# A change to a kernel

A Trainium2 kernel in raw Bass. Each change is traced through the code before it is run; then its result is given, and at the end why.

## The inputs

From the reference program:

~~~python
kernel_name = 'mk_perceiver_d2_seqx_r4_5b85a5'
~~~

The reference program's inputs, by name, type and shape:

~~~text
x: float32 [64, 64, 256]
ctx_1024: float32 [64, 256, 256]
mask_BxS2_ik0: int32 [64, 256]
L0_xattn_Wq: float32 [256, 256]
L0_xattn_bq: float32 [256]
L0_xattn_Wk: float32 [256, 256]
L0_xattn_bk: float32 [256]
L0_xattn_Wv: float32 [256, 256]
L0_xattn_bv: float32 [256]
L0_xattn_Wo: float32 [256, 256]
L0_xattn_bo: float32 [256]
L0_attn_context: float32 [2, 512, 192]
L0_attn_Wq: float32 [256, 1024]
L0_attn_Wk: float32 [192, 1024]
L0_attn_Wv: float32 [192, 1024]
L0_attn_Wout: float32 [1024, 256]
L0_attn_bout: float32 [256]
L0_ffn_ew: float32 [6, 3]
L0_ffn_act_w: float32 [6]
L0_ffn_We: float32 [20, 256, 256]
L0_ffn_be: float32 [20, 256]
L0_ffn_Wq: float32 [6, 256, 256]
L0_ffn_Wk: float32 [6, 256, 256]
L0_ffn_Wv: float32 [6, 256, 256]
L0_ffn_Wo: float32 [6, 256, 256]
L0_ffn_ln_g: float32 [256]
L0_ffn_ln_b: float32 [256]
L1_attn_A: float32 [16]
L1_attn_W_b: float32 [16, 256]
L1_attn_b_b: float32 [16]
L1_attn_W_c: float32 [256, 16]
L1_attn_b_c: float32 [256]
L1_attn_D: float32 [256]
L1_attn_W_t: float32 [1, 256]
L1_attn_b_t: float32 [1]
L1_attn_W_o: float32 [256, 256]
L1_attn_b_o: float32 [256]
L1_ffn_W_fc: float32 [1024, 256]
L1_ffn_b_fc: float32 [1024]
L1_ffn_A_fc: float32 [16, 256]
L1_ffn_B_fc: float32 [1024, 16]
L1_ffn_W_proj: float32 [256, 1024]
L1_ffn_b_proj: float32 [256]
L1_ffn_A_proj: float32 [16, 1024]
L1_ffn_B_proj: float32 [256, 16]
~~~

## The kernel

This version passes the check below. Parts that the changes do not touch are left out, as marked.

~~~python
from contextlib import ExitStack
import concourse.bass as bass
from concourse import mybir
F32 = mybir.dt.float32
I32 = mybir.dt.int32
ALU = mybir.AluOpType
ACT = mybir.ActivationFunctionType
AX = mybir.AxisListType
RMAX = bass.bass_isa.ReduceOp.max
P = 128
B, S, D = 64, 64, 256
TOK = B * S
# ... lines 13 to 16 left out
NBLK = TOK // BLK
# ... lines 18 to 116 left out
def pairs(eng, step, peel=True):
    step(0, 0, True, False)
    step(1, 1, False, False)
    with eng.Fori(1, NBLK // 2 - 1) as i:
        for j in range(2):
            step(i * 2 + j, j, False, False)
    step(NBLK - 2, 0, False, False)
    step(NBLK - 1, 1, False, True)
def block_rows(x):
    return x.rearrange("(s p) d -> p s d", p=P)
class FfnWeights:
# ... lines 128 to 230 left out
    def vector_quantise(self, dve, bank, m):
# ... lines 232 to 237 left out
        dve.reciprocal(self.inv_scale[:, one], self.scale[:, one]).then_inc(self.quant_step, 1)
# ... lines 239 to 372 left out
def stage_masked_attention(nc, mem, const, front, common, x_in, ctx_in, mask_in, W_turned, b_columns, b_o):
    HEADS, DIM = 16, 16
    HALF_HEADS = P // DIM
    PAIRS = HEADS // 2
    KT = CTX // P
    UNITS = TOK // P
    STEPS = PAIRS
    PER_BATCH = STEPS // 2
    ROW, ROWS = 4, 2 * DIM
    GROUPS = 2 * DH
# ... lines 383 to 416 left out
    row_sum = mem.sb("row_sum", [P, 2, PAIRS])
    inv_sum = mem.sb("inv_sum", [P, 2, PAIRS])
# ... lines 419 to 451 left out
    exp_done = mem.sem("exp_done")
# ... lines 453 to 456 left out
    inv_ready = mem.sem("inv_ready")
# ... lines 458 to 461 left out
    y_ready = mem.sem("y_ready")
# ... lines 463 to 465 left out
    def units(eng, body):
        body(0, 0, True, False)
        body(1, 1, False, False)
        with eng.Fori(1, UNITS // 2 - 1) as i:
            for k in range(2):
                body(i * 2 + k, k, False, False)
        body(UNITS - 2, 0, False, False)
        body(UNITS - 1, 1, False, True)
# ... lines 474 to 479 left out
    def has_second(u):
        return not isinstance(u, int) or u + 2 < UNITS
# ... lines 482 to 484 left out
    def _(sp):
# ... lines 486 to 503 left out
        units(sp, load_unit)
    @block.gpsimd
    def _(pool):
# ... lines 507 to 530 left out
        def scale_probs(u, t):
            b, s = t // PER_BATCH, t % PER_BATCH
            pool.wait_ge(inv_ready, u * STEPS + t + 1)
            two = slice(s * 2, s * 2 + 2)
            pool.tensor_tensor(prob[:, b, two, :], prob[:, b, two, :], inv_sum[:, b, two].unsqueeze(2).to_broadcast([P, 2, CTX]), ALU.mult)\
# ... lines 536 to 568 left out
        units(pool, body)
    @block.tensor
    def _(pe):
# ... lines 572 to 599 left out
        def project_v(v_, b, behind_output):
            pe.wait_ge(k_copied, v_ * 2 + 2)
            if behind_output is not None:
                pe.wait_ge(y_ready, behind_output)
# ... lines 604 to 639 left out
        def attend(u, k, j):
            b, hf = j // DH, j % DH
            pe.wait_ge(turn_copied, u * STEPS + 2 * j + 2)
            if j == 0:
                pe.wait_ge(v_copied, u * 2 + 2)
            if hf == 0 and (b == 1 or positive(u)):
                pe.wait_ge(o_picked, u * 4 + b * 2)
            for kt in range(KT):
                for r in range(ROW):
                    p = hf * ROW + r
                    mm = pe.matmul(heads[r * ROWS:(r + 1) * ROWS, hf * P:(hf + 1) * P], v[:, k, b * KT + kt, p * ROWS:(p + 1) * ROWS],
                                   probT[:, b * PER_BATCH + p // 2, p % 2, kt, :], start=(kt == 0), stop=(kt == KT - 1))
            mm.then_inc(heads_ready, 1)
        def attend_batch(u, k, b):
            for j in range(b * DH, (b + 1) * DH):
                attend(u, k, j)
# ... lines 656 to 701 left out
        units(pe, body)
        attend_batch(UNITS - 1, 1, 1)
        pe.wait_ge(y_ready, UNITS - 1)
        project_o(UNITS - 1, 1)
    @block.scalar
    def _(act):
# ... lines 708 to 733 left out
        def exp(u, t):
            b, s = t // PER_BATCH, t % PER_BATCH
            act.wait_ge(min_found, u * STEPS + t + 1)
            for i in range(2):
                p = s * 2 + i
                ins = act.activation(prob[:, b, p, :], prob[:, b, p, :], ACT.Exp, bias=row_min[:, b, p:p + 1], scale=-1.0,
                                     accum_out=row_sum[:, b, p:p + 1])
            ins.then_inc(exp_done, 1)
# ... lines 742 to 785 left out
        units(act, body)
    @block.vector
    def _(dve):
# ... lines 789 to 846 left out
        def invert(u, t):
            b, s = t // PER_BATCH, t % PER_BATCH
            two = slice(s * 2, s * 2 + 2)
            dve.wait_ge(exp_done, u * STEPS + t + 1)
            dve.reciprocal(inv_sum[:, b, two], row_sum[:, b, two]).then_inc(inv_ready, 1)
        def finish(u, k):
            dve.wait_ge(bias_added, u + 1)
            dve.wait_ge(y_mm, u + 2)
            dve.tensor_tensor(x_of(u), ring[0][:, 0:D], x_of(u), ALU.add).then_inc(y_ready, 1)
        def body(u, k, first, last):
# ... lines 857 to 859 left out
            invert(u, 2)
# ... lines 861 to 864 left out
            invert(u, 3)
# ... lines 866 to 869 left out
            invert(u, 4)
# ... lines 871 to 874 left out
            invert(u, 5)
# ... lines 876 to 878 left out
            invert(u, 6)
            if not last:
                k_lo(u + 1, 1 - k, 1)
            invert(u, 7)
            pick(u, k, 0)
            if not first:
                finish(u - 1, 1 - k)
# ... lines 886 to 888 left out
            if not last:
                find_min(u + 1, 1 - k, 1)
                invert(u + 1, 0)
                find_min(u + 1, 1 - k, 2)
                find_min(u + 1, 1 - k, 3)
                invert(u + 1, 1)
            if isinstance(u, int):
                front.find_top(dve, u if u <= 1 else u - UNITS + 4)
# ... lines 897 to 916 left out
        invert(0, 0)
        find_min(0, 0, 2)
        find_min(0, 0, 3)
        invert(0, 1)
        units(dve, body)
        pick(UNITS - 1, 1, 1)
        finish(UNITS - 1, 1)
def stage_wide_attention(nc, mem, const, front, cell_front, x_out):
    CD, KEYS, HEADS, DIM = front.CD, front.KEYS, front.HEADS, front.DIM
# ... lines 926 to 928 left out
    UNITS = HEADS * NBLK
# ... lines 930 to 963 left out
    row_sum = mem.sb("row_sum", [P, 2, SUB])
    inv_sum = mem.sb("inv_sum", [P, 2, SUB])
# ... lines 966 to 1007 left out
    exp_done = mem.sem("exp_done")
    inv_ready = mem.sem("inv_ready")
# ... lines 1010 to 1019 left out
    y_ready = mem.sem("y_ready")
# ... lines 1021 to 1061 left out
    def _(sp):
# ... lines 1063 to 1070 left out
        def unit(pair, par, n, u_par, edge):
# ... lines 1072 to 1078 left out
            if h == HEADS - 1:
# ... lines 1080 to 1082 left out
                if n >= 2:
                    store(n - 2)
        def store(n):
            sp.wait_ge(y_added, n * 2 + ((HEADS - 1) * NBLK + 1) * 2)
            sp.dma_start(block_rows(x_out[n * BLK:(n + 1) * BLK, :]), x_all[:, n * SUB:(n + 1) * SUB, :]).then_inc(y_stored, 16)
# ... lines 1088 to 1090 left out
        for n in (NBLK - 2, NBLK - 1):
            store(n)
        sp.wait_ge(y_stored, 16 * NBLK)
    @block.gpsimd
    def _(pool):
# ... lines 1096 to 1124 left out
        with pool.Fori(NBLK, UNITS) as u:
# ... lines 1126 to 1128 left out
    def _(pe):
# ... lines 1130 to 1155 left out
        def attend(u, u_par, hf, par, part):
            if part == 0:
                for s in range(2):
                    for a in (HI, LO):
                        pe.wait_ge(turned[a][hf * 2 + s], u * 16 + 16)
                if not isinstance(u, int) or u >= 1:
                    pe.wait_ge(o_lo, u * 2 - 1 + hf)
            for k in range(KB // 2):
                kb = part * (KB // 2) + k
                for i, (a, b) in enumerate(PASSES):
                    mm = pe.matmul(pv_banks[hf][:, :], v[:, par, a, kb, :], probT[:, u_par, hf, :, b, kb, :],
                                   start=(kb == 0 and i == 0), stop=(kb == KB - 1 and i == 2))
            if part == 1:
                mm.then_inc(pv_ready, 1)
        def project_out(half, hf, par):
# ... lines 1171 to 1175 left out
            mm.then_inc(y_ready, 1)
# ... lines 1177 to 1180 left out
        def unit(pair, par, n, u_par, edge):
# ... lines 1182 to 1186 left out
            for s in range(SUB):
# ... lines 1188 to 1193 left out
                if s < 2 or edge != "last":
                    pe.wait_ge(exp_done, g + s + 1)
# ... lines 1196 to 1209 left out
                if s == 3:
                    attend(u, u_par, 0, par, 0)
                elif edge != "first":
                    hf, part = (s + 1) // 2, (s + 1) % 2
                    attend(u - 1, 1 - u_par, hf, before, part)
# ... lines 1215 to 1251 left out
        for hf, part in ((0, 1), (1, 0), (1, 1)):
            attend(UNITS - 1, 1, hf, 1, part)
        for hf in range(2):
            half = UNITS * 2 - 2 + hf
# ... lines 1256 to 1258 left out
    def _(act):
# ... lines 1260 to 1285 left out
        def exp(u, u_par, s):
# ... lines 1287 to 1290 left out
            act.activation(prob[:, s % 2, :], score[:, s % 2, :], ACT.Exp, bias=neg_max[:, s % 2:s % 2 + 1], scale=s_up[:, 0:1],
                           accum_out=row_sum[:, u_par, s:s + 1]).then_inc(exp_done, 1)
        def take_leading(u, s):
            g = u * SUB + s
            act.wait_ge(exp_done, g + 1)
# ... lines 1296 to 1351 left out
        for hf in range(2):
            output_hi(UNITS * 2 - 2 + hf, hf)
    @block.vector
    def _(dve):
# ... lines 1356 to 1377 left out
        def add_output(half, hf, n, u_par):
            dve.wait_ge(y_ready, half + 1)
            for s in range(hf * 2, hf * 2 + 2):
                x = x_all[:, rows(n * SUB + s, 1), :].rearrange("p s d -> p (s d)")
                ins = dve.scalar_tensor_tensor(x, misc_ps[:, s % 2 * D:(s % 2 + 1) * D], inv_sum[:, u_par, s:s + 1], x, ALU.mult, ALU.add)
# ... lines 1383 to 1389 left out
        def invert_sum(u, u_par, s):
            dve.wait_ge(exp_done, u * SUB + s + 1)
            dve.reciprocal(inv_sum[:, u_par, s:s + 1], row_sum[:, u_par, s:s + 1]).then_inc(inv_ready, 1)
# ... lines 1393 to 1444 left out
        def find_scales():
# ... lines 1446 to 1448 left out
            dve.reciprocal(down[:, :], up[:, :]).then_inc(scale_step, 1)
# ... lines 1450 to 1483 left out
        for hf in range(2):
            output_lo(UNITS * 2 - 2 + hf, hf)
            add_output(UNITS * 2 - 2 + hf, hf, NBLK - 1, 1)
def stage_cell(nc, mem, const, front, x_in, W_own, ln_g, ln_b, x_out):
    HEADS = 8
    DIM = D // HEADS
    ROW = HEADS // DH
    GROUPS = SUB * DH
# ... lines 1492 to 1527 left out
    row_sum = mem.sb("row_sum", [P, ROW, GROUPS])
    inv_sum = mem.sb("inv_sum", [P, ROW, GROUPS])
# ... lines 1530 to 1559 left out
    exp_done = mem.sem("exp_done")
    summed = mem.sem("summed")
    inv_ready = mem.sem("inv_ready")
# ... lines 1563 to 1565 left out
    y_ready = mem.sem("y_ready")
# ... lines 1567 to 1569 left out
    PAIRS = 3 * NODES
# ... lines 1571 to 1661 left out
    def _(pe):
# ... lines 1663 to 1757 left out
        def attend(X):
            for s in range(SUB):
                for b in range(2):
                    tok = slice(s * P + b * S, s * P + (b + 1) * S)
                    for hf in range(DH):
                        keys = slice(hf * S, (hf + 1) * S)
                        for r in range(ROW):
                            mm = pe.matmul(ring[hf][r * DIM:(r + 1) * DIM, tok], v[keys, X, s, b, r * DIM:(r + 1) * DIM],
                                           probT[keys, r, tok], start=True, stop=True)
                        if s == SUB - 1 and b == 1:
                            mm.then_inc(attended, 1)
# ... lines 1769 to 1801 left out
        def body(i, last):
            for c, X in slots():
# ... lines 1804 to 1810 left out
                attend(X)
# ... lines 1812 to 1851 left out
    def _(act):
# ... lines 1853 to 1889 left out
        def exp(a, r, X):
            act.wait_ge(subtracted, a * ROW + r + 1)
            act.activation(prob[:, X, r, :], prob[:, X, r, :], ACT.Exp, scale=SCALE).then_inc(exp_done, 1)
# ... lines 1893 to 1913 left out
        def store(i, X):
            act.wait_ge(y_ready, i * 2 + X + 1)
            act.dma_start(block_rows(x_out[rows((i * 2 + X) * BLK, BLK), :]), x_res[:, X]).then_inc(y_stored[X], 16)
        def body(i, last):
            for c, X in slots():
# ... lines 1919 to 1931 left out
                if final and X == 1:
                    store(i, 0)
# ... lines 1934 to 1953 left out
                if c == NODES - 1:
                    for pair in range(SUB // 2):
                        if pair == 0 and not (isinstance(i, int) and i == 0 and X == 0):
                            act.wait_ge(y_ready, i * 2 + X)
# ... lines 1958 to 1969 left out
                else:
# ... lines 1971 to 1975 left out
                    if not (final and X == 0):
                        store(i, X)
# ... lines 1978 to 1983 left out
    def _(dve):
# ... lines 1985 to 2036 left out
        def add_up(a, X, r):
            dve.wait_ge(exp_done, a * ROW + r + 1)
            dve.tensor_reduce(row_sum[:, r, :], groups(prob[:, X, r, :]), AX.X, ALU.add).then_inc(summed, 1)
        def invert_and_divide(a, X, part):
            some = slice(0, EARLY) if part == 0 else slice(EARLY, ROW)
            dve.wait_ge(summed, a * ROW + some.stop)
            dve.reciprocal(inv_sum[:, some, :], row_sum[:, some, :]).then_inc(inv_ready, 1)
            dve.wait_ge(inv_ready, a * 2 + part + 1)
            for r in range(some.start, some.stop):
                dve.tensor_tensor(groups(prob[:, X, r, :]), groups(prob[:, X, r, :]),
                                  inv_sum[:, r, :].unsqueeze(2).to_broadcast([P, GROUPS, S]), ALU.mult).then_inc(prob_ready, 1)
# ... lines 2048 to 2050 left out
        def finish(i, X, last):
            blk = i * 2 + X
            use = ring_end_at(i, X) if last else ring_at(i, NODES - 1, X)
            dve.wait_ge(ring_copied, use + output_at(X, last) + DH)
            last_norm.vector_stats(dve, blk, z)
            last_norm.vector_apply(dve, blk, z, False, z)
            dve.wait_ge(last_norm.xn_ready, blk + 1)
            dve.tensor_tensor(z[:, :, :], z[:, :, :], g_row[:, :].unsqueeze(1).to_broadcast([P, SUB, D]), ALU.mult).then_inc(z_step, 1)
            dve.wait_ge(res_ready, blk + 1)
            dve.wait_ge(z_step, blk + 1)
            dve.tensor_tensor(x_res[:, X], x_res[:, X], z[:, :, :], ALU.add).then_inc(y_ready, 1)
# ... lines 2062 to 2070 left out
        def body(i, last):
            for c, X in slots():
# ... lines 2073 to 2082 left out
                if final and X == 1:
                    finish(i, 0, last)
# ... lines 2085 to 2108 left out
                if c == NODES - 1 and not (final and X == 0):
                    finish(i, X, last)
        rounds(dve, body)
def stage_context_attention(nc, mem, const, x_in, ctx_even, ctx_odd, x_out):
    PAIR = 2 * S
    UNITS = TOK // PAIR
    NBUF = 8
    KT = CTX // P
    ident, mhalf = const["ident"], const["mhalf"]
    x_sb = mem.sb("x", [P, NBUF, D])
    HALF = 2 * KT * D
    ctx_both = mem.sb("ctx", [P, NBUF // 2, 3 * HALF])
    stats = mem.sb("stats", [P, 2, 6])
    cell = mem.sb("cell", [P, 1])
    mean_var = mem.sb("mean_var", [P, NBUF, 2])
    var_eps = mem.sb("var_eps", [P, 2, 1])
    rstd = mem.sb("rstd", [P, NBUF, 1])
# ... lines 2126 to 2131 left out
    row_sum = mem.sb("row_sum", [P, 2])
    inv_sum = mem.sb("inv_sum", [P, 2])
# ... lines 2134 to 2139 left out
    x_loaded = [mem.sem(f"x_loaded{i}") for i in range(NBUF)]
    ctx_loaded = [mem.sem(f"ctx_loaded{i}") for i in range(NBUF)]
# ... lines 2142 to 2152 left out
    exp_done = mem.sem("exp_done")
# ... lines 2154 to 2156 left out
    inv_ready = mem.sem("inv_ready")
    y_ready = mem.sem("y_ready")
    y_stored = [mem.sem(f"y_stored{i}") for i in range(2)]
    block = mem.block()
    def units(eng, step, tail):
        for k in range(NBUF):
            step(k, k)
        with eng.Fori(1, UNITS // NBUF - 1) as i:
            for k in range(NBUF):
                step(i * NBUF + k, k)
        for k in range(NBUF):
            step(UNITS - NBUF + k, k)
        tail()
# ... lines 2170 to 2178 left out
    def loaded(u, k):
        return 16 * ((u - k) // NBUF + 1) if isinstance(u, int) else (u - k) * (16 // NBUF) + 16
    def turns_to(u, k, part):
        return u * 2 + part + 1 if even(k) else u * 2 + 2
    def copies_to(u, k):
        return (u - k) * 3 + k // 2 * 6 + (4 if even(k) else 6)
    def exists(u, k, ahead):
        return not isinstance(u, int) or 0 <= u + ahead < UNITS
    @block.sync
    def _(sp):
        def load(u, k, i=None):
            if not isinstance(u, int) or u >= NBUF:
                sp.wait_ge(y_ready, u - NBUF + 1)
            sp.dma_start(x_sb[:, k, :], x_in[rows(u * PAIR, PAIR), :]).then_inc(x_loaded[k], 16)
            at, wide, source = (0, HALF, ctx_even) if even(k) else (HALF, 2 * HALF, ctx_odd)
            n = u // 2 if isinstance(u, int) else i * (NBUF // 2) + k // 2
            sp.dma_start(ctx_both[:, k // 2, at:at + wide], source[rows(n, 1)].rearrange("u p c -> p (u c)")).then_inc(ctx_loaded[k], 16)
        for k in range(NBUF):
            load(k, k)
        with sp.Fori(1, UNITS // NBUF) as i:
            for k in range(NBUF):
                load(i * NBUF + k, k, i)
    @block.gpsimd
    def _(pool):
        def store(u, k):
            pool.wait_ge(var_ready, u + 1)
            pool.tensor_tensor(var_eps[:, k % 2, :], mean_var[:, k, 1:2], const["eps"][:, 0:1], ALU.add).then_inc(eps_added, 1)
            pool.wait_ge(eps_added, u + 1)
            pool.tensor_tensor(rstd[:, k, :], var_eps[:, k % 2, :], mhalf[:, 0:1], ALU.pow).then_inc(rstd_ready, 1)
        units(pool, store, lambda: None)
    @block.tensor
    def _(pe):
        def turn_unit(u, k):
            j = k % 2
            pe.wait_ge(xn_ready, u + 1)
            for part in range(3 if even(k) else 1):
                bank = turn[part if even(k) else 3]
                if part == 0:
                    for h in range(DH):
                        mm = pe.transpose(bank[:, h * P:(h + 1) * P], xn[:, j, h * P:(h + 1) * P], ident[:, :])
                else:
                    if part == 1:
                        pe.wait_ge(ctx_loaded[k], loaded(u, k))
                    for t in range(2 * KT):
                        mm = pe.transpose(bank[:, t * P:(t + 1) * P],
                                          ctx_of(k)[:, t // KT, t % KT, (part - 1) * P:part * P], ident[:, :])
                mm.then_inc(turned, 1)
        def scores(u, k):
            j = k % 2
            pe.wait_ge(turn_copied, copies_to(u, k))
            if even(k):
                pe.wait_ge(rest_copied, u + 2)
            else:
                pe.wait_ge(ctx_loaded[k], loaded(u, k))
            if exists(u, k, -2):
                pe.wait_ge(exp_done, u - 1)
            for b in range(2):
                for h in range(DH):
                    mm = pe.matmul(score[j][b * S:(b + 1) * S, 0:CTX], xnT[:, j, h, b * S:(b + 1) * S],
                                   ctxT_of(k)[:, h, b * CTX:(b + 1) * CTX], start=(h == 0), stop=(h == DH - 1))
            mm.then_inc(score_ready, 1)
        def turn_probs(u, k):
            j = k % 2
            pe.wait_ge(exp_done, u + 1)
            if exists(u, k, -1):
                pe.wait_ge(probT_copied, u)
            for t in range(KT):
                mm = pe.transpose(probT_ps[:, t * P:(t + 1) * P], prob[:, j, t * P:(t + 1) * P], ident[:, :])
            mm.then_inc(probT_ready, 1)
        def attend(u, k):
            j = k % 2
            pe.wait_ge(probT_copied, u + 1)
            if exists(u, k, -1):
                pe.wait_ge(y_ready, u)
            for b in range(2):
                for t in range(KT):
                    mm = pe.matmul(out_ps[b * S:(b + 1) * S, 0:D], probT[:, j, t, b * S:(b + 1) * S],
                                   ctx_of(k)[:, b, t, :], start=(t == 0), stop=(t == KT - 1))
            mm.then_inc(out_ready, 1)
        def step(u, k):
            scores(u, k)
            if exists(u, k, -1):
# ... lines 2261 to 2270 stand in the diff
        units(pe, step, tail)
    @block.scalar
    def _(act):
        def copy_turned(u, k):
            j = k % 2
            for part in range(2 if even(k) else 1):
                bank = turn[part if even(k) else 3]
                act.wait_ge(turned, turns_to(u, k, part))
                if part == 0:
                    if exists(u, k, -2):
                        act.wait_ge(score_ready, u - 1)
                    act.activation(xnT[:, j].rearrange("p h t -> p (h t)"), bank[:, 0:D], ACT.Copy).then_inc(turn_copied, 2)
                else:
                    act.activation(ctxT_of(k)[:, part - 1, :], bank[:, :], ACT.Copy).then_inc(turn_copied, 2)
        def copy_probT(u, k):
            act.wait_ge(probT_ready, u + 1)
            if exists(u, k, -2):
                act.wait_ge(out_ready, u - 1)
            act.activation(probT[:, k % 2].rearrange("p t q -> p (t q)"), probT_ps[:, 0:KT * P], ACT.Copy).then_inc(probT_copied, 1)
        def exp(u, k):
            j = k % 2
            act.wait_ge(max_ready, u + 1)
            if exists(u, k, -2):
                act.wait_ge(probT_ready, u - 1)
                act.wait_ge(inv_ready, u - 1)
            act.activation(prob[:, j, :], score[j][:, 0:CTX], ACT.Exp, bias=neg_max[:, j:j + 1],
                           accum_out=row_sum[:, j:j + 1]).then_inc(exp_done, 1)
        def step(u, k):
            if exists(u, k, -1):
                copy_probT(u - 1, (k - 1) % NBUF)
# ... lines 2301 to 2313 stand in the diff
        for j in range(2):
            act.wait_ge(y_stored[j], 16 * (UNITS // 2))
    @block.vector
    def _(dve):
        def ln_stats(u, k):
            dve.wait_ge(x_loaded[k], loaded(u, k))
            dve.bn_stats(stats[:, k % 2, :], x_sb[:, k, :]).then_inc(stats_ready, 1)
            dve.wait_ge(stats_ready, u + 1)
            dve.memset(cell[:, :], 0.0)
            dve.bn_aggr(mean_var[:, k, :], stats[:, k % 2, :]).then_inc(var_ready, 1)
        def copy_turned(u, k):
            if even(k):
                dve.wait_ge(turned, turns_to(u, k, 2))
                dve.tensor_copy(ctxT_of(k)[:, 1, :], turn[2][:, :]).then_inc(rest_copied, 2)
        def ln_apply(u, k):
            dve.wait_ge(rstd_ready, u + 1)
            if exists(u, k, -2):
                dve.wait_ge(turned, turns_to(u - 2, k - 2, 0))
            dve.wait_ge(var_ready, u + 1)
            dve.tensor_scalar(xn[:, k % 2, :], x_sb[:, k, :], mean_var[:, k, 0:1], rstd[:, k, :],
                              ALU.subtract, ALU.mult).then_inc(xn_ready, 1)
        def find_max(u, k):
            j = k % 2
            dve.wait_ge(score_ready, u + 1)
            dve.tensor_reduce(row_max[:, j:j + 1], score[j][:, 0:CTX], AX.X, ALU.max).then_inc(max_found, 1)
            dve.wait_ge(max_found, u + 1)
# ... lines 2340 to 2349 stand in the diff
                dve.wait_ge(y_stored[j], 16 * ((u - j) // 2) if isinstance(u, int) else (u - j) * 8)
            dve.scalar_tensor_tensor(y_sb[:, j, :], out_ps[:, 0:D], inv_sum[:, j:j + 1], x_sb[:, k, :],
                                     ALU.mult, ALU.add).then_inc(y_ready, 1)
        def step(u, k):
            find_max(u, k)
            if exists(u, k, 2):
                ln_stats(u + 2, (k + 2) % NBUF)
# ... lines 2357 to 2370 stand in the diff
    DELTA_AT = 32
    EARLY = 4
    HI, LO = 0, 1
    PASSES = ((HI, HI), (HI, LO), (LO, HI))
    F32R = mybir.dt.float32r
    TURNED = 3
    ident = const["ident"]
    bank = [mem.ps(f"bank{i}", [P, 512]) for i in range(8)]
    turn_banks, in_banks, out_banks, prep_banks = bank[0:2], bank[2:3], bank[4:6], bank[6:8]
    ffn_banks = [bank[3], bank[6], bank[7]]
    norm = BlockNorm(mem, const, turn_banks)
    wo = mem.sb("wo", [P, DH, D])
    woT = mem.sb("woT", [P, DH, D])
    woT_skip = mem.sb("woT_skip", [P, DH, D])
    wc = mem.sb("wc", [P, DH, N + 1])
    wb = mem.sb("wb", [N, D])
    wt = mem.sb("wt", [N, D])
    w_in = mem.sb("w_in", [P, DH, DELTA_AT + N])
    rows2 = mem.sb("rows2", [DH, P])
    skip = mem.sb("skip", [P, DH])
    a_col = mem.sb("a_col", [N, 1])
    bb_col = mem.sb("bb_col", [N, 1])
    bt_col = mem.sb("bt_col", [N, 1])
    half_bt = mem.sb("half_bt", [N, 1])
    bo_row = mem.sb("bo_row", [N + 1, D])
    w_state = mem.sb("w_state", [N + 1, D])
    x_all = ffn.x_all
    skip_split = mem.sb("skip_split", [P, 2, DH, D], F32R)
    in_split = mem.sb("in_split", [P, 2, DH, DELTA_AT + N], F32R)
    xnT = mem.sb("xnT", [P, TURNED, 2, DH, BLK], F32R)
    gate = mem.sb("gate", [N, BLK])
    decay = mem.sb("decay", [N, BLK])
    drive = mem.sb("drive", [N, BLK])
    state = mem.sb("state", [N + 1, 2, BLK])
    w_loaded = mem.sem("w_loaded")
    zeroed = mem.sem("zeroed")
    prep_ready = mem.sem("prep_ready")
    prep_copied = mem.sem("prep_copied")
    prep_done = mem.sem("prep_done")
    prep_step = mem.sem("prep_step")
    turn_hi = mem.sem("turn_hi")
    x_loaded = [mem.sem(f"x_loaded{n}") for n in range(EARLY)]
    rest_loaded = mem.sem("rest_loaded")
    in_ready = mem.sem("in_ready")
    tanh_done = mem.sem("tanh_done")
    drive_done = mem.sem("drive_done")
    gate_step = mem.sem("gate_step")
    decay_done = mem.sem("decay_done")
    starts_cut = mem.sem("starts_cut")
    state_done = mem.sem("state_done")
    out_ready = mem.sem("out_ready")
    y_ready = mem.sem("y_ready")
    block = mem.block()
    LOADS = 12
    def of_block(n):
        return x_all[:, rows(n * SUB, SUB), :]
    def steps(eng, step):
        for n in range(NBLK):
            step(n, n % 2, n == 0)
    def follows(n, ahead):
        return not isinstance(n, int) or n + ahead < NBLK
    @block.sync
    def _(sp):
        sp.dma_start(of_block(0), block_rows(x_in[0:BLK, :])).then_inc(x_loaded[0], 16)
        sp.wait_ge(zeroed, 2)
        col = lambda v: v.rearrange("(n a) -> n a", a=1)
        sp.dma_start(wo[:, :, :], W_o.rearrange("(t p) i -> p t i", p=P)).then_inc(w_loaded, 16)
        sp.dma_start(wb[:, :], W_b).then_inc(w_loaded, 16)
        sp.dma_start(wt[:, :], W_t.rearrange("a d -> (a d)").partition_broadcast(N)).then_inc(w_loaded, 16)
        for t in range(DH):
            sp.dma_start(wc[:, t, 0:N], W_c[t * P:(t + 1) * P, :]).then_inc(w_loaded, 16)
            sp.dma_start(wc[:, t, N:N + 1], col(b_c[t * P:(t + 1) * P])).then_inc(w_loaded, 16)
        sp.dma_start(rows2[:, :], D_skip.rearrange("(t p) -> t p", p=P)).then_inc(w_loaded, 16)
        sp.dma_start(a_col[:, :], col(A)).then_inc(w_loaded, 16)
        sp.dma_start(bb_col[:, :], col(b_b)).then_inc(w_loaded, 16)
        sp.dma_start(bt_col[:, :], b_t.partition_broadcast(N)).then_inc(w_loaded, 16)
        sp.dma_start(bo_row[N:N + 1, :], b_o.rearrange("(a d) -> a d", a=1)).then_inc(w_loaded, 16)
        for n in range(1, EARLY):
            sp.dma_start(of_block(n), block_rows(x_in[n * BLK:(n + 1) * BLK, :])).then_inc(x_loaded[n], 16)
        sp.dma_start(x_all[:, EARLY * SUB:, :], block_rows(x_in[EARLY * BLK:, :])).then_inc(rest_loaded, 16)
# ... lines 2451 to 2460 left out
    def _(pe):
# ... lines 2462 to 2484 left out
        def project_out(n, j, first):
# ... lines 2486 to 2488 left out
            for half in range(2):
                if not first:
                    pe.wait_ge(y_ready, n * 2 + half - 1)
# ... lines 2492 to 2499 left out
        def step(n, j, first):
# ... lines 2501 to 2520 left out
        steps(pe, step)
        ffn.tensor_low_rank(pe, ffn_banks, ffn.fc_loras, ffn.loras)
    @block.scalar
    def _(act):
# ... lines 2525 to 2544 left out
        def step(n, j, first):
# ... lines 2546 to 2564 left out
        steps(act, step)
    @block.vector
    def _(dve):
# ... lines 2568 to 2610 left out
        def finish(n):
            for half in range(2):
                x = x_all[:, rows(n * SUB + half * 2, 2), :].rearrange("p s d -> p (s d)")
                dve.wait_ge(out_ready, n * 2 + half + 1)
                dve.tensor_tensor(x, out_banks[half][:, :], x, ALU.add).then_inc(y_ready, 1)
        def step(n, j, first):
# ... lines 2617 to 2634 left out
            finish(n)
# ... lines 2636 to 2652 left out
        steps(dve, step)
def stage_ffn(nc, mem, const, ffn, x_out):
# ... lines 2655 to 2671 left out
    y_ready = mem.sem("y_ready")
# ... lines 2673 to 2687 left out
    def _(pe):
# ... lines 2689 to 2703 left out
        def project(n, j, first, last):
            for s in range(SUB):
                if s % 2 == 0 and not first:
                    pe.wait_ge(y_ready, n * 2 + s // 2 - 1)
# ... lines 2708 to 2715 left out
        def step(n, j, first, last):
# ... lines 2717 to 2720 left out
        pairs(pe, step)
    @block.scalar
    def _(act):
# ... lines 2724 to 2736 left out
        def store(n, j, first, last):
            act.wait_ge(y_ready, (n + 1) * 2)
            act.dma_start(block_rows(x_out[rows(n * BLK, BLK), :]), of_block(n)).then_inc(y_stored, 16)
        def step(n, j, first, last):
# ... lines 2741 to 2743 left out
            store(n, j, first, last)
        turned_hi(0)
        pairs(act, step)
        act.wait_ge(y_stored, 16 * NBLK)
    @block.vector
    def _(dve):
# ... lines 2750 to 2752 left out
        def finish(n):
            dve.wait_ge(bias_added, n + 1)
            for half in range(2):
                x = x_all[:, rows(n * SUB + half * 2, 2), :].rearrange("p s d -> p (s d)")
                dve.wait_ge(out_ready, n * 2 + half + 1)
                dve.tensor_tensor(x, out_banks[half][:, :], x, ALU.add).then_inc(y_ready, 1)
# ... lines 2759 to 2770 left out
        def step(n, j, first, last):
# ... lines 2772 to 2776 left out
            finish(n)
# ... lines 2778 to 2780 left out
        pairs(dve, step)
def build(nc, a, out):
# ... lines 2783 to 2787 left out
    with ExitStack() as outer:
# ... lines 2789 to 2809 left out
        with ExitStack() as both:
            shared = Memory(nc, both, "tail")
# ... lines 2812 to 2852 left out
~~~

## The check

Each version is built for the chip and then run in the instruction-level simulator with its race detector on. The run must end, and the outputs must be finite and agree with the reference within bounds. A version can fail by a data race, a semaphore race, a deadlock, NaN or inf, wrong values, a read of memory that it has not written, or a refusal by the build. The simulator fills memory that was never written with NaN and refuses most reads of bytes that still belong to an earlier tile. The race detector takes semaphore waits and drains, with what follows from them, as order. Queue order serves between TensorE's matmuls and transposes, except in the row-tile case below; on another engine it does not order a compute instruction's write after an earlier compute instruction's read, whatever the distance. It also counts as data races, when nothing orders them, two engines on one PSUM bank and 32-partition quadrant, reads included; two matmuls from different row tiles of one tiling mode into one bank and quadrant; and two Pool instructions in which different Q7 cores both read or both write the same 16 partitions, the cores being counted from each operand's start partition. A wait on an engine's compute instruction covers its earlier compute instructions. Most reads of SBUF or PSUM bytes last written under another tensor's name are refused, padding included.

## Change 1, to the kernel above

~~~diff
--- before.py
+++ after.py
@@ -2261,10 +2261,11 @@
                 turn_probs(u - 1, (k - 1) % NBUF)
             if exists(u, k, 1):
                 turn_unit(u + 1, (k + 1) % NBUF)
-            if exists(u, k, -1):
-                attend(u - 1, (k - 1) % NBUF)
+            if exists(u, k, -2):
+                attend(u - 2, (k - 2) % NBUF)
         def tail():
             turn_probs(UNITS - 1, NBUF - 1)
+            attend(UNITS - 2, NBUF - 2)
             attend(UNITS - 1, NBUF - 1)
         turn_unit(0, 0)
         keep_clock(pe, ident, out_ps, 24)
@@ -2301,13 +2302,14 @@
             exp(u, k)
             if exists(u, k, 1):
                 copy_turned(u + 1, (k + 1) % NBUF)
-            if exists(u, k, -1):
-                store(u - 1, (k - 1) % NBUF)
+            if exists(u, k, -2):
+                store(u - 2, (k - 2) % NBUF)
         def store(u, k):
             act.wait_ge(y_ready, u + 1)
             act.dma_start(x_out[rows(u * PAIR, PAIR), :], y_sb[:, k % 2, :]).then_inc(y_stored[k % 2], 16)
         def tail():
             copy_probT(UNITS - 1, NBUF - 1)
+            store(UNITS - 2, NBUF - 2)
             store(UNITS - 1, NBUF - 1)
         copy_turned(0, 0)
         units(act, step, tail)
@@ -2340,10 +2342,14 @@
             if exists(u, k, -2):
                 dve.wait_ge(exp_done, u - 1)
             dve.tensor_scalar(neg_max[:, j:j + 1], row_max[:, j:j + 1], -1.0, None, ALU.mult).then_inc(max_ready, 1)
+        def invert(u, k):
+            j = k % 2
+            dve.wait_ge(exp_done, u + 1)
+            if exists(u, k, -2):
+                dve.wait_ge(y_ready, u - 1)
+            dve.reciprocal(inv_sum[:, j:j + 1], row_sum[:, j:j + 1]).then_inc(inv_ready, 1)
         def finish(u, k):
             j = k % 2
-            dve.wait_ge(exp_done, u + 1)
-            dve.reciprocal(inv_sum[:, j:j + 1], row_sum[:, j:j + 1]).then_inc(inv_ready, 1)
             dve.wait_ge(inv_ready, u + 1)
             dve.wait_ge(out_ready, u + 1)
             if exists(u, k, -2):
@@ -2357,14 +2363,20 @@
             if exists(u, k, 1):
                 copy_turned(u + 1, (k + 1) % NBUF)
             if exists(u, k, -1):
-                finish(u - 1, (k - 1) % NBUF)
+                invert(u - 1, (k - 1) % NBUF)
+            if exists(u, k, -2):
+                finish(u - 2, (k - 2) % NBUF)
             if exists(u, k, 2):
                 ln_apply(u + 2, (k + 2) % NBUF)
         for k in range(2):
             ln_stats(k, k)
             ln_apply(k, k)
         copy_turned(0, 0)
-        units(dve, step, lambda: finish(UNITS - 1, NBUF - 1))
+        def tail():
+            invert(UNITS - 1, NBUF - 1)
+            finish(UNITS - 2, NBUF - 2)
+            finish(UNITS - 1, NBUF - 1)
+        units(dve, step, tail)
 def stage_scan(nc, mem, const, ffn, x_in, A, W_b, b_b, W_c, b_c, D_skip, W_t, b_t, W_o, b_o):
     N = A.shape[0]
     DELTA_SCALE, DELTA_MIN = 0.99, 0.01
~~~

### Trace

1. Hunks in order.
 - PE `step`: `attend(u - 1)` becomes `attend(u - 2)`. This touches `out_ps`, `probT`, `ctx_both`, `probT_copied`, `y_ready`, `out_ready`.
 - PE `tail`: `attend(UNITS - 2)` is added before `attend(UNITS - 1)`.
 - ACT `step` and `tail`: `store` runs two units behind (`y_sb`, `y_ready`, `y_stored`).
 - DVE: new `invert(u, k)` takes the `exp_done` wait and the reciprocal out of `finish`, and adds `wait_ge(y_ready, u - 1)` (`row_sum`, `inv_sum`, `inv_ready`).
 - DVE `step`: `invert(u - 1)`, then `finish(u - 2)`, before `ln_apply(u + 2)`.
 - DVE `tail`: invert U-1, finish U-2, finish U-1, with U for `UNITS` = 4096 / 128 = 32.

2. `out_ps` has one buffer. Can `attend(u)` overwrite a sum that is still unread? It waits `y_ready >= u`, which is finish(u-1).
 - PE step 2 runs attend(0) with no `y_ready` wait. The only earlier writer is `keep_clock` on the same PE queue.
 - Step 3 runs attend(1) with `y_ready >= 1`, raised by finish(0) in DVE step 2.
 - Step 16 runs attend(14) with `y_ready >= 14`, from finish(13) in DVE step 15.
 - The tail runs attend(30) with `y_ready >= 30` and attend(31) with `y_ready >= 31`.
 - The reader waits `out_ready >= u + 1`. Reads and writes of the bank alternate, so overwrite and bank collision are both excluded.

3. `probT` has two slots and now lives one unit longer. Is slot 0 rewritten before attend reads it? `copy_probT(u)` waits `out_ready >= u - 1`, which is attend(u-2).
 - ACT step 3 runs copy_probT(2) into slot 0 and needs `out_ready >= 1`. That is attend(0) in PE step 2.
 - ACT step 16 runs copy_probT(15) and needs 14, which is attend(13) in PE step 15.
 - The tail runs copy_probT(31) and needs 30, which is attend(29) in PE step 31, before the PE tail.
 The slot is protected and each increment comes from an earlier PE step.

4. `probT_ps` and `prob`. `turn_probs(u)` waits `probT_copied >= u`, so its single PSUM bank has been read. `exp(u)` waits `probT_ready >= u - 1`, so `prob[:, j]` has been transposed before reuse. Neither pair moved.

5. `inv_sum` has two slots and is now inverted one step before use. Does invert(u) overwrite what finish(u-2) still reads? VectorE queue order does not serve here under the check.
 - invert(2), in step 3, waits `y_ready >= 1`. finish(0) in step 2 raises it.
 - invert(15), in step 16, waits 14. finish(13) in step 15 gives it.
 - Tail invert(31) waits 30. finish(29) in step 31 gives it.
 - invert(0) and invert(1) have no earlier reader and skip the wait.
 The new wait orders the write after the read and never waits for a later DVE instruction.

6. The read of `inv_sum`. The Trainium skill's VectorE page says that DRAIN does not make a same-engine read-after-write safe and that a [P,1] scalar can be read stale. `finish` keeps `dve.wait_ge(inv_ready, u + 1)`. For finish(0) in step 2 the counter is already 2 after invert(1). The increments come from one engine in order and the threshold is a minimum, so reaching 1 still implies invert(0). The scalar is fresh.

7. `row_sum`. invert(u) waits `exp_done >= u + 1`, so the accumulator output has been written. exp(u) waits `inv_ready >= u - 1`, which is invert(u-2). exp(2) needs 1, from invert(0) in DVE step 1. exp(16) needs 15, from invert(14) in DVE step 15. The overwrite is ordered, and separating invert from finish does not delay it by a step.

8. `y_sb` and its stores. finish(u) waits for all earlier stores of its parity.
 - finish(2) is in step 4. `16 * ((2 - 0) // 2)` = 16, from store(0) in ACT step 2.
 - For symbolic u, finish(14) asks `(14 - 0) * 8` = 112 = 7 stores of units 0, 2 .. 12. store(12) is in ACT step 14, while finish(14) is in DVE step 16.
 - Tail finish(31) asks 16 * 15, ending with store(29) in ACT step 31.
 The next store of that parity needs this finish's `y_ready`, so no later DMA can fill the count. The final wait `16 * (UNITS // 2)` = 256 matches 16 stores per parity.

9. Input slots live longer. `load(u)` waits `y_ready >= u - 7`, which is finish(u-8). That finish waited for attend(u-8), so both `x_sb[:, k]` and the ctx half are free. load(8) needs `y_ready` 1, from DVE step 2. ln_stats(8) is in step 6. A middle one: load(18) needs 11, from finish(10) in step 12, and ln_stats(18) is in step 16. Eight slots leave room. The hidden lines of `ctx_of` and `ctxT_of` are untouched, and the transposed copies are read by `scores`, whose place is unchanged.

10. Deadlock, followed through middle step 16.
 - PE scores(16) needs ACT's copy in step 15 and `exp_done` 15.
 - DVE find_max(16) follows it. ACT exp(16) then needs `max_ready` 17.
 - PE turn_probs(15) needs `exp_done` 16, from ACT step 15. turn_unit(17) needs `xn_ready` 18, from ln_apply(17) in DVE step 15.
 - DVE copy_turned(17) does nothing because 17 is odd. At step 17, copy_turned(18) waits for PE turn_unit(18), which stands before attend(15).
 - invert(15) needs `exp_done` 16. finish(14) needs attend(14), whose `probT_copied >= 15` came from ACT step 15.
 - ACT store(14) needs finish(14), and nothing before that on PE or DVE needs an ACT item behind the store.
 - ln_apply(18), behind finish(14), is needed only in PE step 17.
 The step has no cycle.

11. Edges. Steps 0 and 1 skip attend, store and finish. Step 1 runs invert(0). In the tail PE issues turn_probs(31), attend(30), attend(31). ACT copies probT(31) before store(30), so attend(31) gets `probT_copied` 32. DVE runs finish(30) on `out_ready` 31, which releases attend(31), and then finish(31) on 32. Every unit is finished and stored once, with no cycle in the tail.

12. Waits removed or moved elsewhere. `row_max[:, j]` is rewritten at u after `score_ready >= u + 1`. PE had waited `exp_done >= u - 1`, and exp(u-2) had waited for `max_ready`. `stats` and `xn` go through `var_ready`, `rstd_ready` and `turned`. None of these chains used the old finish position. The new index forms `(k - 2) % NBUF` keep parity and slot: step k = 0 gives 6 for unit u-2. No tile, dtype or operand is new.

13. Weighing. The riskiest new access is invert's write of `inv_sum[:, j]` beside finish's earlier read, closed by `dve.wait_ge(y_ready, u - 1)`. Next is the longer life of `probT`, closed by `act.wait_ge(out_ready, u - 1)`. Every count is met by an earlier instruction and the arithmetic per unit is unchanged. The forecast is that the version passes.

Verdict before the run: it passes the check (chance of passing: 95 in 100).

### Result

The version passed the check. It also gave the right result on a Trainium2 chip.

## Why change 1 passed

A near version failed with a data race:

~~~text
RaceCondition: Single-core race (core 0)
WRITE(ctx_inv_sum) without proper synchronization with prior op READ(ctx_inv_sum) which is DVE instruction #4922, but this WRITE is only synchronized with DVE instructions through #4920.
[cut]
~~~

From that version to this one:

~~~diff
--- before.py
+++ after.py
@@ -2346,4 +2346,6 @@
             j = k % 2
             dve.wait_ge(exp_done, u + 1)
+            if exists(u, k, -2):
+                dve.wait_ge(y_ready, u - 1)
             dve.reciprocal(inv_sum[:, j:j + 1], row_sum[:, j:j + 1]).then_inc(inv_ready, 1)
         def finish(u, k):
~~~

The riskiest spot is `invert(u)`, which rewrites `inv_sum[:, j:j + 1]` while `finish(u - 2)` reads the same slot. The line `dve.wait_ge(y_ready, u - 1)` closes it, because finish(u-2) is what raises `y_ready` to u-1.

The near version lacks exactly that guard. Its message names a WRITE of `ctx_inv_sum` after a READ by DVE instruction #4922, synchronised only through #4920. The pair is this reciprocal and the `scalar_tensor_tensor` two units back, the only writer and the only reader of `inv_sum` in this stage. The rule comes from the check: queue order on VectorE does not order a write after an earlier read.

The passing kernel had no such wait, yet was ordered. There finish(u-2) stood in DVE step u-1, ahead of find_max(u). exp(u) waits `max_ready` u+1, and the reciprocal waits `exp_done` u+1. A wait on an engine's compute instruction covers its earlier compute instructions, so the read was covered. The change puts finish(u-2) in step u, behind find_max(u), so `exp_done` no longer covers it. Inside the steps `dve.wait_ge(max_found, u + 1)` of the next find_max still does, since it waits on a later DVE instruction. The tail has no find_max before invert(31), so the read by finish(29) is uncovered there. The numbers fit: after the `neg_max` write of unit 31 come the reciprocal of unit 30 and then that read, two instructions on.

The longer life of `probT` holds through `act.wait_ge(out_ready, u - 1)`; `out_ps` and `y_sb`, whose writer and reader moved together, are still guarded through `pe.wait_ge(y_ready, u)` and the `y_stored` wait. No wait needs a later step, and inside the step the trace in step 10 found no cycle.

The trace in hindsight. The forecast was right. Step 5 decided it: the new `y_ready` wait orders invert(u) after finish(u-2), with 1, 14 and 30 for units 2, 15 and 31. Recounting the counts in steps 2, 3, 7, 8, 9 and 10 gives the same values, such as 16, 112 and 240 for `y_stored`. The near version's message confirms that the wait in step 5 is needed; by the printed code it is the tail's invert(31) that needs it, as the `max_found` waits already order units 2 and 15, which the trace did not note. The trace did not work out why the old position was safe without it. Step 9 left `ctx_of` and `ctxT_of` open, since their lines are left out; the simulator pass settles that doubt for the check, and the correct chip result supports it for that run.

To carry over. When a deferred consumer moves behind the instruction whose semaphore chain used to cover its read, check that the next write of that slot comes behind a wait on the consumer itself or on a later compute instruction of its engine, or behind an explicit drain, even on the same VectorE queue.
